# A change to a kernel

A Trainium2 kernel in raw Bass. Each change is traced through the code before it is run; then its result is given, and at the end why.

## The inputs

From the reference program:

~~~python
kernel_name = 'mk_conv_seq_d2_conv_nchw256_r2_78722a'
~~~

The reference program's inputs, by name, type and shape:

~~~text
x: float32 [16, 128, 32, 32]
L0_conv_ln1_g: float32 [128]
L0_conv_ln1_b: float32 [128]
L0_conv_qkv_w: float32 [384, 128]
L0_conv_qkv_b: float32 [384]
L0_conv_proj_w: float32 [128, 128]
L0_conv_proj_b: float32 [128]
L0_conv_rpb_table: float32 [225, 8]
L0_conv_ln2_g: float32 [128]
L0_conv_ln2_b: float32 [128]
L0_conv_w1: float32 [512, 128]
L0_conv_b1: float32 [512]
L0_conv_w2: float32 [128, 512]
L0_conv_b2: float32 [128]
L0_conv_rpi: int32 [64, 64]
L1_conv_in_w: float32 [128, 128, 1, 1]
L1_conv_in_b: float32 [128]
L1_conv_out_w: float32 [128, 128, 1, 1]
L1_conv_out_b: float32 [128]
L1_conv_dilh_w: float32 [128, 1, 1, 7]
L1_conv_dilv_w: float32 [128, 1, 7, 1]
L1_conv_pyr_w: float32 [4, 32, 4, 3, 3]
L1_conv_pyr_b: float32 [4, 32]
L1_conv_fuse_w: float32 [128, 1, 1, 1]
L1_conv_fuse_b: float32 [128]
L1_conv_dw11_w: float32 [128, 1, 1, 1]
L1_conv_dw11_b: float32 [128]
L1_conv_cr_w: float32 [3, 128, 1, 3, 3]
L1_conv_cr_b: float32 [3, 128]
L1_conv_batt_w1: float32 [16, 128, 1, 1]
L1_conv_batt_b1: float32 [16]
L1_conv_batt_w2: float32 [5, 16, 1, 1]
L1_conv_batt_b2: float32 [5]
L1_conv_conv_w: float32 [128, 128, 1, 1]
L1_conv_conv_b: float32 [128]
L1_conv_fac_w: float32 [128, 128, 1, 1]
L1_conv_fac_b: float32 [128]
L1_conv_fgm_w1: float32 [128, 128, 1, 1]
L1_conv_fgm_b1: float32 [128]
L1_conv_fgm_w2: float32 [128, 128, 1, 1]
L1_conv_fgm_b2: float32 [128]
L1_conv_fgm_alpha: float32 [128, 1, 1]
L1_conv_fgm_beta: float32 [128, 1, 1]
L1_conv_fgm_boost: float32 [128, 1, 1]
L1_conv_vis_w: float32 [1, 128, 3, 3]
L1_conv_vis_b: float32 [1]
L1_conv_base_weights: float32 [5]
~~~

## The kernel

This version passes the check below. Parts that the changes do not touch are left out, as marked.

~~~python
from contextlib import ExitStack
import numpy as np
import concourse.bass as bass
from concourse import mybir
F32 = mybir.dt.float32
I32 = mybir.dt.int32
ALU = mybir.AluOpType
ACT = mybir.ActivationFunctionType
AX = mybir.AxisListType
IMAGES, C, SIDE = 16, 128, 32
TOK = SIDE * SIDE
P = 128
CH = TOK // P
HALF = TOK // 2
WS, HEADS = 8, 8
WT = WS * WS
HD = C // HEADS
WIN = TOK // WT
PAIRS = WIN // 2
HP = HEADS // 2
VW = 2 * HD + 2
# ... lines 22 to 27 left out
GIVEN = {0: (22, 3), 1: (28, 2)}
# ... lines 29 to 102 left out
def swin_conv_kernel(nc, x, cols, rows, mats, cons, rel_index, out):
    with ExitStack() as ctx:
        def sb(name, *free, dt=F32):
            return ctx.enter_context(nc.sbuf_tensor(name, [P, *free], dt))
        def sem(name):
            return ctx.enter_context(nc.semaphore(name))
        cons_sb, cols_sb, mats_sb = sb("cons_sb", NCONS), sb("cols_sb", NCOLS), sb("mats_sb", NMATS)
        rows_sb = sb("rows_sb", NROWS)
        def con(name):
            at, width = CONS[name]
            return cons_sb[:, at:at + width]
        def col(name, k=0):
            return cols_sb[:, COLS[name][0] + k:COLS[name][0] + k + 1]
# ... lines 116 to 134 left out
        boost = sb("boost", CH, C)
        base = sb("base", ROUTES)
        half_vis_b = sb("half_vis_b", 1)
# ... lines 138 to 144 stand in the diff
        resT = sb("resT", CH, C)
# ... lines 146 to 152 stand in the diff
        score = sb("score", 3, HEADS, WT)
        probT = sb("probT", 2, HP, P)
        stats1, mv1, std1, rstd1 = sb("stats1", CH, 6), sb("mv1", CH, 2), sb("std1", CH), sb("rstd1", CH)
        shift1, shift2 = sb("shift1", CH), sb("shift2", CH)
        nT1 = sb("nT1", CH, C)
        stats2, mv2, std2, rstd2 = sb("stats2", CH, 6), sb("mv2", CH, 2), sb("std2", CH), sb("rstd2", CH)
        row_max = sb("row_max", 3, HEADS)
        inverse = sb("inverse", 2, HEADS)
        attn_tok = sb("attn_tok", 2, C)
        xm = sb("xm", TOK)
        act = sb("act", SIDE, SIDE)
        hor, ver, pyr = sb("hor", S1, S1), sb("ver", S1, S1), sb("pyr", S1, S1)
        hv, py = sb("hv", SIDE, SIDE), sb("py", SIDE, SIDE)
# ... lines 166 to 170 left out
        fa, fb, fc, fd, xe, xo = (fft[:, k] for k in range(6))
# ... lines 172 to 192 left out
        bank = [ctx.enter_context(nc.psum_tensor(f"bank{i}", [P, HALF], F32)) for i in range(8)]
# ... lines 194 to 208 left out
        rel_rows_sb = sem("rel_rows_sb")
        setup_dve = sem("setup_dve")
# ... lines 211 to 217 stand in the diff
        ln1_std = sem("ln1_std")
        ln1_inv = sem("ln1_inv")
        nT_sb = sem("nT_sb")
        res_sb = sem("res_sb")
        nT_ps = sem("nT_ps")
        nC_sb = sem("nC_sb")
# ... lines 224 to 228 left out
        v_ps = sem("v_ps")
        v_sb = sem("v_sb")
        s_ps = sem("s_ps")
        s_biased = sem("s_biased")
# ... lines 233 to 239 left out
        oT_sb = sem("oT_sb")
# ... lines 241 to 251 left out
        xm_sb = sem("xm_sb")
# ... lines 253 to 278 left out
        pyr_sb = sem("pyr_sb")
        pyr_stacked = sem("pyr_stacked")
        pyc_ps = sem("pyc_ps")
        py_sb = sem("py_sb")
        xe_sb = sem("xe_sb")
# ... lines 284 to 289 stand in the diff
        t_sb = sem("t_sb")
        r1_ps = sem("r1_ps")
        r1_sb = sem("r1_sb")
        w_ps = sem("w_ps")
        w_sb = sem("w_sb")
        r2_ps = sem("r2_ps")
        ge_sb = sem("ge_sb")
        go_sb = sem("go_sb")
# ... lines 298 to 301 left out
        ae_ps = sem("ae_ps")
        ae_sb = sem("ae_sb")
        ao_ps = sem("ao_ps")
        ao_sb = sem("ao_sb")
        te_ps = sem("te_ps")
        te_sb = sem("te_sb")
        to_ps = sem("to_ps")
        to_sb = sem("to_sb")
        be_ps = sem("be_ps")
        be_sb = sem("be_sb")
        bo_ps = sem("bo_ps")
# ... lines 313 to 324 left out
        def natural_windows(ap, a):
            return ap.rearrange("p (a r b s) -> p a b r s", a=4, r=WS, b=4)[:, a]
        def windows(ap, a):
            return ap[:, 256 * a:256 * a + 256].rearrange("p (b r s) -> p b r s", b=4, r=WS)
# ... lines 329 to 335 left out
        def _(sp):
            sp.dma_start(mats_sb[:], mats).then_inc(loaded, 16)
            sp.dma_start(cols_sb[:], cols).then_inc(loaded, 16)
            sp.dma_start(cons_sb[:], cons).then_inc(loaded, 16)
            sp.dma_start(rows_sb[:], rows.broadcast_to([P, NROWS])).then_inc(loaded, 16)
            sp.dma_start(x_in[:], x[0]).then_inc(x_loaded, 16)
            index = k_heads_flat[:, 0:WT * WT].bitcast(I32)
            low, high = slice(0, WT * WT // 2), slice(WT * WT // 2, WT * WT)
# ... lines 344 to 350 stand in the diff
            def spread_edge(n):
                sp.wait_ge(z_copied, n + 1)
                for k in range(2):
                    sp.dma_start(z_half(k), z_sb[32 * k:32 * k + 9].rearrange("p h w -> p (h w)"))\
                      .then_inc(z_out, 16)
                sp.wait_ge(z_out, 32 * n + 32)
                for y in range(3):
                    taps = bass.AP(z_dram, y * (3 * GRID1 + S1), [[S1, SIDE], [GRID1 + 1, 3], [1, SIDE]])
                    sp.dma_start(z_rows[0:SIDE, 3 * y:3 * y + 3], taps).then_inc(z_in, 16)
            def widen_edge(n):
                sp.wait_ge(edge_tanhed, n + 1)
                sp.dma_start(edge_dram[:], edge_rows[0:SIDE]).then_inc(edge_out, 16)
                sp.wait_ge(edge_out, 16 * n + 16)
                sp.dma_start(edge.rearrange("p h w -> p (h w)"), bass.AP(edge_dram, 0, [[0, P], [1, TOK]]))\
                  .then_inc(edge_sb, 16)
            def stack_pyramid(n):
                sp.wait_ge(pyr_sb, 2 * n + 2)
                sp.wait_ge(given_sb, 2 * n + 2)
# ... lines 369 to 371 left out
                for s in range(3):
                    part = slice(32 * s, 32 * s + 32)
                    for j in range(4):
                        own = flat[32 * j:32 * j + 32]
                        if j not in GIVEN:
                            sp.dma_start(pyr_stack[part, j, 0:end], own[:, s:s + end]).then_inc(pyr_stacked, 16)
                            continue
                        first, tile = GIVEN[j]
                        low = (1 + first) * S1
                        sp.dma_start(pyr_stack[part, j, 0:low - s], own[:, s:low]).then_inc(pyr_stacked, 16)
                        sp.dma_start(pyr_stack[part, j, low - s:end], given[32 * tile:32 * tile + 32, 0:end - low + s])\
                          .then_inc(pyr_stacked, 16)
            def store(n):
                sp.wait_ge(out_sb, 2 * n + 2)
                sp.dma_start(out[n], y_out[:]).then_inc(stored, 16)
            def spread_keys(i):
                sp.wait_ge(k_sb, 2 * i + 2)
                for h in range(HEADS):
                    part = slice(HD * h, HD * h + HD)
                    sp.dma_start(k_heads[part, h].rearrange("p w k -> p (w k)"), kC[part, :]).then_inc(kh_dma, 16)
            sp.wait_ge(z_zeroed, 1)
            for at in (0, 33 * S1):
                sp.dma_start(bass.AP(z_dram, at, [[GRID1, 9], [1, S1]]), z_sb[0:9, 0]).then_inc(z_rim, 16)
            sp.wait_ge(z_rim, 32)
            load(1)
            sp.wait_ge(zeroed, 1)
# ... lines 398 to 418 left out
            sp.wait_ge(stored, 16 * IMAGES)
        @block.tensor
        def _(pe):
            def turn4(dst, src, k):
                for c in range(4):
                    at = (4 * k + c) * P
                    last = pe.transpose(dst[:, c * P:(c + 1) * P], src[:, at:at + P], ident)
                return last
            def multiply4(dst, src, k, weights, first=None):
                for c in range(4):
                    at = (4 * k + c) * P
# ... lines 430 to 439 stand in the diff
            def key_products(i, k, b):
                pe.wait_ge(nC_sb, 2 * i + k + 1)
                pe.matmul(bank[b][:], w_qkv[:, C:2 * C], nC1[:, HALF * k:HALF * k + HALF],
                          start=True, stop=True).then_inc(k_ps, 1)
            def query_products(i, k, b):
                pe.wait_ge(nC_sb, 2 * i + k + 1)
                pe.matmul(bank[b][:], w_qkv[:, 0:C], nC1[:, HALF * k:HALF * k + HALF],
                          start=True, stop=True).then_inc(q_ps, 1)
            def v(i, k, b):
                wv = w_qkv[:, 2 * C:3 * C].rearrange("p (g e d) -> p e g d", g=HP, e=2)
                for w in range(8):
                    t = nC1[:, (8 * k + w) * WT:(8 * k + w + 1) * WT]
# ... lines 452 to 455 left out
            def scores(i, j):
# ... lines 457 to 459 left out
                else:
                    pe.wait_ge(s_biased, 8 * i + j)
                for e in range(2):
                    w = 2 * j + e
# ... lines 464 to 473 stand in the diff
                    last = pe.transpose(bank[0][:, g * P:(g + 1) * P],
                                        score[:, j % 3, 2 * g:2 * g + 2].rearrange("p h k -> p (h k)"), ident)
                last.then_inc(pT_ps, 1)
            def values(i, j):
                pe.wait_ge(pT_sb, 8 * i + j + 1)
                if j >= 2:
                    pe.wait_ge(oT_sb, 8 * i + j - 1)
                ps = bank[(1, 3)[j % 2]]
                for g in range(HP):
                    for e in range(2):
                        last = pe.matmul(ps[64 * e:64 * e + 64, VW * g:VW * g + VW],
                                         probT[:, j % 2, g, e * WT:(e + 1) * WT],
                                         v_pair[:, 2 * j + e, g].rearrange("p e d -> p (e d)"), start=True, stop=True)
                last.then_inc(o_ps, 1)
# ... lines 488 to 498 stand in the diff
                multiply4(bank[2 - 2 * k], attn_out, k, w_proj).then_inc(proj_ps, 1)
            def n2_transposes(i, k):
# ... lines 501 to 503 left out
                turn4(bank[1 - k], nT_flat, k).then_inc(n2T_ps, 1)
            def up(i, t):
# ... lines 506 to 509 left out
                elif t == 1:
                    pe.wait_ge(oT_sb, 8 * i + 8)
                elif t == 2:
# ... lines 513 to 561 left out
            def in_conv(n, fronts):
                for k in range(2):
                    pe.wait_ge(xm_sb, 2 * n + k + 1)
# ... lines 565 to 567 left out
            def gap_products(n):
                pe.wait_ge(gap_sb, n + 1)
                pe.wait_ge(v_sb, 2 * n + 2)
# ... lines 571 to 578 left out
            def edge_products(n):
                pe.wait_ge(act_sb, 2 * n + 2)
                pe.wait_ge(v_sb, 2 * n + 2)
# ... lines 582 to 597 left out
            def pyramid_pieces():
# ... lines 599 to 603 left out
                while any(chains):
                    tile = min((g for g in range(4) if chains[g]), key=lambda g: busy[g])
                    d, first, end, t = chains[tile].pop(0)
# ... lines 607 to 616 left out
            def pyramid(n, part):
                pe.wait_ge(act_sb, 2 * n + 2)
                pe.wait_ge(xm_sb, 2 * n + 2)
                begin, until = (PYR_TIME * PYR_PARTS[part + k] for k in range(2))
                for at, tile, d, first, t, y0, y1, x0, x1, low, final in PYR_PIECES:
# ... lines 622 to 624 left out
                    to = bank[4 if first == 0 else 5 if tile == d else 3].rearrange("p (h w) -> p h w", w=SIDE)
                    to = to[32 * tile:32 * tile + 32, y0 - first:y1 - first, x0:x1]
# ... lines 627 to 630 left out
                    elif final:
                        last.then_inc(pyr_high_ps, 1)
            def x2_conv(n):
                for k in range(2):
                    pe.wait_ge(z_copied, n + 1)
                    pe.wait_ge(out_sb, 2 * n)
# ... lines 637 to 646 stand in the diff
                    turn4(bank[6 + k], fb, k).then_inc(t_ps, 1)
            def part_products(dst, parts, k):
                for c in range(4):
                    for q in range(4):
                        a, r = divmod(4 * (4 * k + c) + q, 2)
                        at = SIDE * (r if a == 0 else a + 1)
                        last = pe.matmul(dst[32 * q:32 * q + 32, c * P:(c + 1) * P], parts[:, at:at + SIDE],
                                         w1_scaled[:], start=True, stop=True)
                return last
            def r_even(n):
                for k in range(2):
                    pe.wait_ge(xe_sb, n + 1)
                    pe.wait_ge(xs_sb, 2 * n + 2)
                    pe.wait_ge(h_sb, 2 * n + k + 1)
                    part_products(bank[4 + k], xe, k).then_inc(r1_ps, 1)
            def dft_columns(n):
                for k in range(2):
                    pe.wait_ge(t_sb, 2 * n + k + 1)
                    if k == 0:
                        pe.matmul(bank[6][:, 0:P], con("dft_w0"), fa[:, 0:P], start=True, stop=True)
                        last = pe.matmul(bank[6][:, P:4 * P], con("dft_w"), fa[:, P:4 * P], start=True, stop=True)
                    else:
                        last = pe.matmul(bank[7][:], con("dft_w"), fa[:, 4 * P:8 * P], start=True, stop=True)
                    last.then_inc(w_ps, 1)
            def r_odd(n):
                for k in range(2):
                    pe.wait_ge(xo_sb, n + 1)
# ... lines 674 to 687 stand in the diff
                    turn4(bank[6 + k], fa, k).then_inc(te_ps, 1)
            def turn_odd(n):
                for k in range(2):
# ... lines 691 to 703 stand in the diff
                    pe.matmul(bank[6 + k][:], mat("out"), relu[:, HALF * k:HALF * k + HALF],
                              start=True, stop=True).then_inc(out_ps, 1)
            def conv_early(n, j):
                if j == 1:
                    pyramid(n, 4)
                elif j == 2:
                    dft_rows(n)
                elif j == 3:
                    r_even(n)
                elif j == 5:
                    inverse_even(n)
                elif j == 6:
                    turn_even(n)
                elif j == 7:
                    last_even(n)
            def conv_late(n, j):
                if j == 0:
                    pyramid(n, 3)
                elif j == 1:
                    x2_conv(n)
                elif j == 2:
                    turn_spectrum(n)
                elif j == 3:
                    dft_columns(n)
                elif j == 4:
                    r_odd(n)
                elif j == 5:
# ... lines 731 to 758 stand in the diff
                mlp(i, None, f)
            def both(n, i, f, late):
# ... lines 761 to 763 left out
                edge_products(n)
# ... lines 765 to 777 stand in the diff
                        pe.wait_ge(z_copied, n + 1)
# ... lines 779 to 796 stand in the diff
                n2_transposes(i, 0)
# ... lines 798 to 830 left out
            def bias_rows(half):
                pe.wait_ge(onehot_ready, 2 * half + 2)
# ... lines 833 to 838 left out
            def bias_turns(half):
                pe.wait_ge(rel_rows_sb, half + 1)
                pe.wait_ge(xT_sb, 2)
# ... lines 842 to 871 left out
        def _(dve):
            dve.memset(ones[:], 1.0)
            dve.memset(eps[:], LN_EPS)
            def norm_stats(source, stats, mv, done, chunks=range(CH)):
# ... lines 876 to 880 left out
                last.then_inc(done, 1)
            def invert(mv, std, rstd, shift, done, part):
                dve.reciprocal(rstd[:, part], std[:, part])
                dve.drain()
                dve.scalar_tensor_tensor(shift[:, part], mv[:, part, 0], -1.0, rstd[:, part], ALU.mult, ALU.mult)\
                   .then_inc(done, 1)
            def norm1_stats(i, k):
                dve.wait_ge(xT_sb, 2 * i + k + 1)
                norm_stats(lambda c: xT[:, c], stats1, mv1, ln1_var, range(4 * k, 4 * k + 4))
# ... lines 890 to 892 left out
            def bias_max(i, j):
# ... lines 894 to 896 left out
                dve.tensor_tensor(score[:, j % 3].rearrange("p h k -> p (h k)"), bank[2][:], rel_bias[:],
                                  ALU.add).then_inc(s_biased, 1)
# ... lines 899 to 904 left out
            def scale_values(i, j):
                dve.wait_ge(o_ps, 8 * i + j + 1)
                ps = bank[(1, 3)[j % 2]][:, 0:HP * VW].rearrange("p (h d) -> p h d", d=HD + 1)
# ... lines 908 to 912 left out
            def residual_stats(i, k):
                dve.wait_ge(proj_ps, 2 * i + k + 1)
                dve.wait_ge(res_sb, i + 1)
# ... lines 916 to 993 left out
            def taps(n, which):
                for t in which:
                    a, k = divmod(t, 9)
                    src = (hor, ver)[a][:, k // 3:k // 3 + SIDE, k % 3:k % 3 + SIDE]
# ... lines 998 to 1005 left out
            def r_even_bias(n):
                for k in range(2):
                    dve.wait_ge(r1_ps, 2 * n + k + 1)
                    dve.tensor_tensor(fc[:, HALF * k:HALF * k + HALF].rearrange("p (g c) -> p g c", g=4),
                                      bank[4 + k].rearrange("p (g c) -> p g c", g=4),
                                      two_b1[:].unsqueeze(1).broadcast_to([P, 4, C]), ALU.add).then_inc(r1_sb, 1)
            def boosted(n):
# ... lines 1013 to 1017 left out
                last.then_inc(w_sb, 1)
                dve.drain()
                dve.tensor_tensor(fb[0:1, 0:C], fb[0:1, 0:C], dc_b2[0:1], ALU.add).then_inc(w_sb, 1)
            def even_product(n):
                dve.drain()
                dve.tensor_tensor(fc, fc, fb, ALU.mult).then_inc(ge_sb, 1)
            def odd_product(n):
                dve.drain()
                for k in range(2):
                    h = slice(HALF * k, HALF * k + HALF)
                    dve.wait_ge(r2_ps, 2 * n + k + 1)
                    dve.tensor_tensor(fd[:, h], bank[4 + k][:], fb[:, h], ALU.mult).then_inc(go_sb, 1)
# ... lines 1030 to 1043 left out
            def mix_pyramid(n):
                dve.drain()
                dve.tensor_tensor(py[:], py[:], grid(xm[:]), ALU.add).then_inc(pyramid_mixed, 1)
# ... lines 1047 to 1050 left out
            def square_sum(n):
                dve.wait_ge(be_sb, 2 * n + 2)
                dve.wait_ge(bo_sb, 2 * n + 2)
                dve.tensor_tensor(fa, fa, fb, ALU.add).then_inc(sq_sb, 1)
# ... lines 1055 to 1061 left out
            def conv_slot(n, j):
                if j == 0:
                    odd_part(n)
                elif j == 1:
                    mix_input(n)
                    sum_edge(n)
                elif j == 2:
                    mix_magnitudes(n)
                elif j == 3:
                    r_even_bias(n)
                elif j == 4:
                    boosted(n)
                    even_product(n)
                elif j == 5:
                    odd_product(n)
# ... lines 1077 to 1082 stand in the diff
                    if j + 2 < PAIRS:
# ... lines 1084 to 1091 stand in the diff
                norm1(f)
            def both(n, i, f, late):
                bias_max(i, 0)
                if late is not None:
# ... lines 1096 to 1098 left out
                if late is not None:
                    add_magnitude(late)
                attention_vectors(n)
                if late is not None:
# ... lines 1103 to 1108 left out
                odd_part(n)
                for j in range(1, PAIRS):
# ... lines 1111 to 1116 stand in the diff
                        r_even_bias(n)
                    if j + 2 < PAIRS:
                        bias_max(i, j + 2)
                    if j == 1:
                        sum_edge(n)
# ... lines 1122 to 1129 stand in the diff
                taps(n, range(SLOT_TAPS[PAIRS], SLOT_TAPS[PAIRS + 1]))
# ... lines 1131 to 1138 stand in the diff
                gate_pyramid(n)
                mix_pyramid(n)
# ... lines 1141 to 1177 left out
            def onehot(half):
                part = slice(half * WT * WT // 2, (half + 1) * WT * WT // 2)
# ... lines 1180 to 1190 left out
            for half in range(2):
                dve.wait_ge(rel_ps, half + 1)
# ... lines 1193 to 1217 left out
            for half in range(2):
                for u in range(2):
                    dve.wait_ge(rel_ps, 3 + 2 * half + u)
                    of = rel_banks[2 * half + u].rearrange("p (r g h) -> p h g r", r=4, g=4)
                    dve.tensor_copy(to[:, half, u], of[:, 0:HEADS])
            dve.drain()
            dve.sem_inc(setup_dve, 1)
# ... lines 1225 to 1229 left out
            conv_only(IMAGES - 1)
        @block.scalar
# ... lines 1232 to 1245 stand in the diff
                act_.wait_ge(ln1_var, 2 * i + 2)
                act_.activation(std1[:], mv1[:, :, 1], ACT.Sqrt, bias=eps[:]).then_inc(ln1_std, 1)
            def deviation2(i, k):
                act_.wait_ge(ln2_var, 2 * i + k + 1)
                act_.activation(std2[:, 4 * k:4 * k + 4], mv2[:, 4 * k:4 * k + 4, 1], ACT.Sqrt, bias=eps[:])\
                    .then_inc(ln2_std, 1)
            def normalise(dst, source, rstd, shift, chunks, done):
                for c in chunks:
                    last = act_.activation(dst[:, c], source[:, c], ACT.Identity, bias=shift[:, c:c + 1],
                                           scale=rstd[:, c:c + 1])
                last.then_inc(done, 1)
            def normalise1(i):
                act_.wait_ge(ln1_inv, i + 1)
                for k in range(2):
                    normalise(nT1, xT, rstd1, shift1, range(4 * k, 4 * k + 4), nT_sb)
# ... lines 1261 to 1263 left out
            def copy(dst, src):
                return act_.activation(dst, src, ACT.Copy)
            def half(ap, k):
# ... lines 1267 to 1279 stand in the diff
                act_.wait_ge(k_ps, 2 * i + k + 1)
                act_.wait_ge(kh_dma, 16 * HEADS * i)
                act_.activation(kC[:, HALF * k:HALF * k + HALF], bank[b][:], ACT.Identity, bias=fold_b[:, 1:2])\
                    .then_inc(k_sb, 1)
            def v_copy(i, k, b):
                act_.wait_ge(v_ps, 2 * i + k + 1)
                for e in range(2):
                    dst = v_pair[64 * e:64 * e + 64, 8 * k:8 * k + 8, :, e, 0:HD].rearrange("p w g d -> p (w g) d")
                    src = bank[b][64 * e:64 * e + 64, :].rearrange("p (w d) -> p w d", d=HD)
                    last = act_.activation(dst, src, ACT.Copy)
                last.then_inc(v_sb, 1)
# ... lines 1291 to 1294 left out
            def prob_copy(i, j):
                act_.wait_ge(pT_ps, 8 * i + j + 1)
                act_.activation(probT[:, j % 2].rearrange("p g t -> p (g t)"), bank[0][:], ACT.Copy)\
# ... lines 1298 to 1305 stand in the diff
                    k, m = divmod(t, FC)
                    act_.wait_ge(up_ps, 8 * i + t + 1)
                    act_.activation(hidden[:, m, HALF * k:HALF * k + HALF], bank[(2, 3, 1, 0, 2, 3, 1, 2)[t]][:],
                                    ACT.Gelu, bias=fold_b[:, 3 + m:4 + m]).then_inc(up_sb, 1)
                    if f is not None:
                        if t == 3:
                            normalise1(f)
                        elif t == 5:
                            n_copy(f, 0, 4)
                            n_copy(f, 1, 5)
                        elif t == 6:
                            keys(f, 0, 6)
                            keys(f, 1, 7)
                        elif t == 7:
# ... lines 1320 to 1336 left out
            def edge_products_copy(n):
                act_.wait_ge(z_ps, n + 1)
                act_.wait_ge(z_out, 32 * n)
                act_.activation(z_sb[0:64, :, 1:1 + SIDE], bank[7][0:64].rearrange("p (h w) -> p h w", w=SIDE),
                                ACT.Copy).then_inc(z_copied, 1)
# ... lines 1342 to 1347 left out
            def edge_tanh(n):
                act_.wait_ge(edge_summed, n + 1)
                act_.wait_ge(edge_out, 16 * n)
                act_.activation(edge_rows[0:SIDE], edge_sum[0:SIDE], ACT.Tanh, bias=half_vis_b[0:SIDE], scale=0.5)\
                    .then_inc(edge_tanhed, 1)
            def edge_cuts(n):
# ... lines 1354 to 1356 left out
                act_.activation(edge_cut[:], edge[:], ACT.Identity, bias=mix[:, 2, 1:2], scale=mix[:, 2, 0:1])\
                    .then_inc(cut_sb, 1)
            def first_tap(n):
                act_.wait_ge(axis_sb, 2 * n + 1)
                act_.wait_ge(cw_sb, n + 1)
                act_.activation(hv[:], hor[:, 0:SIDE, 0:SIDE], ACT.Identity, bias=hv_bias[:], scale=mix[:, 0, 0:1])\
                    .then_inc(tap_sb, 1)
            def swin_out(i, k):
# ... lines 1365 to 1374 stand in the diff
                act_.activation(pyr[:, 1 + 16 * k:17 + 16 * k, 1:1 + SIDE],
                                bank[4 + k].rearrange("p (h w) -> p h w", w=SIDE), ACT.Identity, bias=fuse_bias[:],
                                scale=col("fuse_w")).then_inc(pyr_sb, 1)
            def given_copy(n):
                act_.wait_ge(pyr_high_ps, 4 * n + 4)
                for first, tile in GIVEN.values():
                    part, count = slice(32 * tile, 32 * tile + 32), SIDE - first
                    act_.activation(pyr_given[part, 0:count, 1:1 + SIDE],
                                    bank[3][part, 0:count * SIDE].rearrange("p (h w) -> p h w", w=SIDE), ACT.Identity,
                                    bias=given_bias[part], scale=col("given_w")[part]).then_inc(given_sb, 1)
            def other_order(dst, k):
# ... lines 1386 to 1393 stand in the diff
                    copy(half(fa, k), bank[6 + k][:]).then_inc(x2_sb, 1)
# ... lines 1395 to 1401 stand in the diff
                    copy(half(fa, k), bank[6 + k][:]).then_inc(t_sb, 1)
# ... lines 1403 to 1414 stand in the diff
                    copy(half(fc, k), bank[6 + k][:]).then_inc(te_sb, 1)
            def turn_odd_copy(n):
                for k in range(2):
                    act_.wait_ge(to_ps, 2 * n + k + 1)
                    copy(half(fd, k), bank[4 + k][:]).then_inc(to_sb, 1)
            def square_even(n):
                for k in range(2):
                    act_.wait_ge(be_ps, 2 * n + k + 1)
                    square(fa, bank[6 + k], k).then_inc(be_sb, 1)
            def square_odd(n):
                for k in range(2):
                    act_.wait_ge(bo_ps, 2 * n + k + 1)
                    square(fb, bank[4 + k], k).then_inc(bo_sb, 1)
            def magnitude(n):
                act_.wait_ge(sq_sb, n + 1)
                act_.activation(fa, fa, ACT.Sqrt).then_inc(mag_sb, 1)
            def rectify(n):
                act_.wait_ge(mixed_sb, n + 1)
                act_.activation(grid(relu), hv[:], ACT.Relu, bias=mix[:, 3, 1:2]).then_inc(relu_sb, 1)
            def out_copy(n):
                for k in range(2):
                    act_.wait_ge(out_ps, 2 * n + k + 1)
                    act_.wait_ge(stored, 16 * n)
                    act_.activation(y_out[:, HALF * k:HALF * k + HALF], bank[6 + k][:], ACT.Identity,
                                    bias=col("out_b")).then_inc(out_sb, 1)
# ... lines 1440 to 1453 left out
            def conv_late(n, j):
# ... lines 1455 to 1458 left out
                elif j == 2:
                    spectrum_turn_copy(n)
                elif j == 5:
                    inverse_odd_copy(n)
                elif j == 6:
                    turn_odd_copy(n)
                    edge_cuts(n)
# ... lines 1466 to 1483 stand in the diff
                deviation2(i, 1)
                normalise2(i, 1)
# ... lines 1486 to 1488 left out
            def both(n, i, f, late):
                in_gelu(n)
                magnitudes(n)
# ... lines 1492 to 1497 stand in the diff
                route_exponent(n)
                for j in range(PAIRS):
# ... lines 1500 to 1502 left out
                        value_copy(i, j - 2)
# ... lines 1504 to 1521 stand in the diff
                normalise2(i, 1)
                n2_copy(i, 0)
                magnitude(n)
                if f is not None:
# ... lines 1526 to 1528 left out
            def conv_only(n):
# ... lines 1530 to 1540 left out
                square_odd(n)
# ... lines 1542 to 1548 stand in the diff
            normalise1(0)
# ... lines 1550 to 1566 left out
        def _(pool):
            pool.memset(z_sb[:], 0.0)
            pool.drain()
            pool.sem_inc(z_zeroed, 1)
# ... lines 1571 to 1582 left out
            pool.sem_inc(zeroed, 1)
            pool.wait_ge(setup_dve, 1)
            def residual_in(i):
                pool.wait_ge(xT_sb, 2 * i + 2)
                pool.sem_inc(pool_turns)
                pool.wait_ge(x1_sb, 2 * i)
                pool.sem_inc(pool_turns)
                pool.tensor_tensor(resT[:], xT[:], proj_shift[:].unsqueeze(1).broadcast_to([P, CH, C]), ALU.add)\
                    .then_inc(res_sb, 1)
# ... lines 1592 to 1594 left out
            def axis_conv(n, a, offsets):
                dst, name = ((hor, "dilh"), (ver, "dilv"))[a]
                body = dst[:, 1:1 + SIDE, 1:1 + SIDE]
                for off in offsets:
                    weight = col(name, off // AXIS_DIL + mid)
                    if off == 0:
                        pool.wait_ge(act_sb, 2 * n + 2)
                        pool.sem_inc(pool_turns)
                        pool.wait_ge(hv_sb, n)
                        pool.sem_inc(pool_turns)
# ... lines 1605 to 1607 left out
                    if a == 0:
                        part = (slice(None), slice(None), slice(lo, hi))
                        of = act_in[:, :, lo + off:hi + off]
                    else:
                        part = (slice(None), slice(lo, hi))
# ... lines 1613 to 1714 left out
~~~

## The check

Each version is built for the chip and then run in the instruction-level simulator with its race detector on. The run must end, and the outputs must be finite and agree with the reference within bounds. A version can fail by a data race, a semaphore race, a deadlock, NaN or inf, wrong values, a read of memory that it has not written, or a refusal by the build. The simulator fills memory that was never written with NaN and refuses most reads of bytes that still belong to an earlier tile.

## Change 1, to the kernel above

~~~diff
--- before.py
+++ after.py
@@ -138,7 +138,6 @@
         dc_b2 = sb("dc_b2", P)
         tiny = sb("tiny", 8)
         x_in = sb("x_in", TOK)
-        xw = sb("xw", TOK)
         attn_out = sb("attn_out", TOK)
         nC1 = attn_out
         x1T = sb("x1T", CH, C)
@@ -146,7 +145,7 @@
         nT = sb("nT", CH, C)
         nC = sb("nC", TOK)
         qC, kC = sb("qC", TOK), sb("kC", TOK)
-        xT = qC.rearrange("p (c d) -> p c d", c=CH)
+        xT = sb("xT", CH, C)
         k_heads = sb("k_heads", HEADS, WIN, WT)
         k_heads_flat = k_heads.rearrange("p h w k -> p (h w k)")
         v_pair = sb("v_pair", WIN, HP, 2, HD + 1)
@@ -211,7 +210,6 @@
         x_loaded = sem("x_loaded")
         stored = sem("stored")
         pool_turns = sem("pool_turns")
-        xw_ready = sem("xw_ready")
         xT_ps = sem("xT_ps")
         xT_sb = sem("xT_sb")
         ln1_var = sem("ln1_var")
@@ -284,6 +282,7 @@
         xo_sb = sem("xo_sb")
         x2_ps = sem("x2_ps")
         x2_sb = sem("x2_sb")
+        pe_turns = sem("pe_turns")
         h_ps = sem("h_ps")
         h_sb = sem("h_sb")
         t_ps = sem("t_ps")
@@ -344,7 +343,7 @@
             sp.dma_start(index[:, low], rel_index[:, low].broadcast_to([P, WT * WT // 2])).then_inc(index_low, 16)
             sp.dma_start(index[:, high], rel_index[:, high].broadcast_to([P, WT * WT // 2])).then_inc(index_high, 16)
             def load(i):
-                sp.wait_ge(xw_ready, i)
+                sp.wait_ge(xT_ps, 2 * i)
                 sp.dma_start(x_in[:], x[i]).then_inc(x_loaded, 16)
             def z_half(k):
                 return bass.AP(z_dram, S1 * (1 + 16 * k), [[GRID1, 9], [1, 16 * S1]])
@@ -430,10 +429,21 @@
                     rhs = first if first is not None and at == 0 else weights
                     last = pe.matmul(dst[:, c * P:(c + 1) * P], src[:, at:at + P], rhs, start=True, stop=True)
                 return last
+            def multiply_tiles(first_bank, src, weights, done, first=None):
+                pe.sem_inc(pe_turns)
+                for c in range(CH):
+                    for q in range(2):
+                        part = slice(64 * q, 64 * q + 64)
+                        rhs = (first if first is not None and c == 0 else weights)[part, part]
+                        for m in range(2):
+                            last = pe.matmul(bank[first_bank + q][64 * m:64 * m + 64, 64 * c:64 * c + 64],
+                                             src[part, c * P + 64 * m:c * P + 64 * m + 64], rhs, start=True, stop=True)
+                        if c == CH - 1:
+                            last.then_inc(done, 1)
             nT_flat, nT1_flat = nT[:].rearrange("p c d -> p (c d)"), nT1[:].rearrange("p c d -> p (c d)")
             def x_transposes(i, k, b):
-                pe.wait_ge(xw_ready, i + 1)
-                turn4(bank[b], xw, k).then_inc(xT_ps, 1)
+                pe.wait_ge(x_loaded, 16 * i + 16)
+                turn4(bank[b], x_in, k).then_inc(xT_ps, 1)
             def n_transposes(i, k, b):
                 pe.wait_ge(nT_sb, 2 * i + k + 1)
                 turn4(bank[b], nT1_flat, k).then_inc(nT_ps, 1)
@@ -464,10 +474,12 @@
                     last = pe.matmul(bank[2][64 * e:64 * e + 64, :], qC[:, w * WT:(w + 1) * WT],
                                      k_heads[:, :, w], start=True, stop=True)
                 last.then_inc(s_ps, 1)
-            def prob_transposes(i, j):
+            def prob_transposes(i, j, f):
                 pe.wait_ge(s_exp, 8 * i + j + 1)
                 if j == 0:
                     pe.wait_ge(v_sb, 2 * i + 2)
+                    if f is not None:
+                        pe.wait_ge(xT_sb, 2 * f + 2)
                 else:
                     pe.wait_ge(pT_sb, 8 * i + j)
                 for g in range(HP):
@@ -488,11 +500,9 @@
             def value_turn(i, j):
                 pe.wait_ge(o_scaled, 8 * i + j + 1)
                 pe.transpose(bank[(1, 3)[j % 2]][:, 3 * P:4 * P], attn_tok[:, j % 2], ident).then_inc(oT_ps, 1)
-            def project(i, k, f=None):
+            def project(i, k):
                 pe.wait_ge(oT_sb, 8 * i + 4 * k + 4)
-                if k == 0 and f is not None:
-                    pe.wait_ge(xT_sb, 2 * f + 1)
-                elif k == 0:
+                if k == 0:
                     pe.wait_ge(s_biased, 8 * i + 8)
                 else:
                     pe.wait_ge(pT_sb, 8 * i + 8)
@@ -637,10 +647,9 @@
                     pe.wait_ge(xs_sb, 2 * n + 1)
                     multiply4(bank[6 + k], xs, k, w2_scaled[:]).then_inc(x2_ps, 1)
             def dft_rows(n):
-                for k in range(2):
-                    pe.wait_ge(x2_sb, 2 * n + k + 1)
-                    pe.wait_ge(pyr_sb, 2 * n + k + 1)
-                    multiply4(bank[4 + k], fa, k, con("dft_h")).then_inc(h_ps, 1)
+                pe.wait_ge(x2_sb, 2 * n + 2)
+                pe.wait_ge(pyr_sb, 2 * n + 2)
+                multiply_tiles(4, fa, con("dft_h"), h_ps)
             def turn_spectrum(n):
                 for k in range(2):
                     pe.wait_ge(h_sb, 2 * n + 2)
@@ -674,14 +683,12 @@
                     pe.wait_ge(r1_sb, 2 * n + k + 1)
                     part_products(bank[4 + k], xo, k).then_inc(r2_ps, 1)
             def inverse_even(n):
-                for k in range(2):
-                    pe.wait_ge(ge_sb, n + 1)
-                    pe.wait_ge(w_sb, 2 * n + 2)
-                    multiply4(bank[6 + k], fc, k, con("even"), con("even0")).then_inc(ae_ps, 1)
+                pe.wait_ge(ge_sb, n + 1)
+                pe.wait_ge(w_sb, 2 * n + 2)
+                multiply_tiles(6, fc, con("even"), ae_ps, con("even0"))
             def inverse_odd(n):
-                for k in range(2):
-                    pe.wait_ge(go_sb, 2 * n + k + 1)
-                    multiply4(bank[4 + k], fd, k, con("odd"), con("odd0")).then_inc(ao_ps, 1)
+                pe.wait_ge(go_sb, 2 * n + 2)
+                multiply_tiles(4, fd, con("odd"), ao_ps, con("odd0"))
             def turn_even(n):
                 for k in range(2):
                     pe.wait_ge(ae_sb, 2 * n + 2)
@@ -691,13 +698,11 @@
                     pe.wait_ge(ao_sb, 2 * n + 2)
                     turn4(bank[4 + k], fb, k).then_inc(to_ps, 1)
             def last_even(n):
-                for k in range(2):
-                    pe.wait_ge(te_sb, 2 * n + k + 1)
-                    multiply4(bank[6 + k], fc, k, con("idft_h")).then_inc(be_ps, 1)
+                pe.wait_ge(te_sb, 2 * n + 2)
+                multiply_tiles(6, fc, con("idft_h"), be_ps)
             def last_odd(n):
-                for k in range(2):
-                    pe.wait_ge(to_sb, 2 * n + k + 1)
-                    multiply4(bank[4 + k], fd, k, con("idft_h")).then_inc(bo_ps, 1)
+                pe.wait_ge(to_sb, 2 * n + 2)
+                multiply_tiles(4, fd, con("idft_h"), bo_ps)
             def out_conv(n):
                 for k in range(2):
                     pe.wait_ge(relu_sb, n + 1)
@@ -731,28 +736,22 @@
                     inverse_odd(n)
                 elif j == 6:
                     turn_odd(n)
-            def next_turns(i, f, k):
-                if k == 0:
-                    pe.wait_ge(s_biased, 8 * i + 8)
-                else:
-                    pe.wait_ge(oT_sb, 8 * i + 7)
-                x_transposes(f, k, 2 - k)
             def swin_rest(i, f):
                 scores(i, 0)
                 scores(i, 1)
+                pe.wait_ge(v_sb, 2 * i + 2)
+                x_transposes(f, 0, 0)
+                x_transposes(f, 1, 1)
                 for j in range(PAIRS):
                     if j + 2 < PAIRS:
                         scores(i, j + 2)
-                    prob_transposes(i, j)
+                    prob_transposes(i, j, f)
                     if j >= 2:
                         value_turn(i, j - 2)
-                    if j == 6:
-                        next_turns(i, f, 0)
                     values(i, j)
                 value_turn(i, 6)
-                project(i, 0, f)
+                project(i, 0)
                 value_turn(i, 7)
-                next_turns(i, f, 1)
                 project(i, 1)
                 n2_transposes(i, 0)
                 n2_transposes(i, 1)
@@ -765,13 +764,16 @@
                 pyramid(n, 0)
                 gap_products(n)
                 pyramid(n, 1)
+                if f is not None:
+                    x_transposes(f, 0, 0)
+                    x_transposes(f, 1, 1)
                 mid_products(n)
                 pyramid(n, 2)
                 for j in range(PAIRS):
                     conv_early(n, j)
                     if j + 2 < PAIRS:
                         scores(i, j + 2)
-                    prob_transposes(i, j)
+                    prob_transposes(i, j, f)
                     if j >= 2:
                         value_turn(i, j - 2)
                     if j == 0 and late is not None:
@@ -779,18 +781,14 @@
                         pe.wait_ge(xs_sb, 2 * n + 1)
                         out_conv(late)
                     conv_late(n, j)
-                    if j == 6 and f is not None:
-                        next_turns(i, f, 0)
-                    elif j == 7:
-                        project(i, 0, f)
+                    if j == 7:
+                        project(i, 0)
                     if j == 1:
                         pe.wait_ge(given_sb, 2 * n + 2)
                     values(i, j)
                 value_turn(i, 6)
                 last_odd(n)
                 value_turn(i, 7)
-                if f is not None:
-                    next_turns(i, f, 1)
                 project(i, 1)
                 pyramid_conv(n, 0)
                 pyramid_conv(n, 1)
@@ -1077,6 +1075,8 @@
             def swin_rest(i, f):
                 bias_max(i, 0)
                 bias_max(i, 1)
+                norm1_stats(f, 0)
+                norm1_stats(f, 1)
                 for j in range(PAIRS):
                     if j > 0:
                         scale_values(i, j - 1)
@@ -1084,8 +1084,6 @@
                         bias_max(i, j + 2)
                 scale_values(i, 7)
                 residual_stats(i, 0)
-                norm1_stats(f, 0)
-                norm1_stats(f, 1)
                 norm2(i, 0)
                 residual_stats(i, 1)
                 norm2(i, 1)
@@ -1111,6 +1109,8 @@
                     if j in (4, 5):
                         conv_slot(n, j)
                     scale_values(i, j - 1)
+                    if j in (1, 2) and f is not None:
+                        norm1_stats(f, j - 1)
                     if j == 1:
                         mix_input(n)
                     elif j == 3:
@@ -1122,8 +1122,6 @@
                     elif j == 2:
                         mix_magnitudes(n)
                     taps(n, range(SLOT_TAPS[j], SLOT_TAPS[j + 1]))
-                if f is not None:
-                    norm1_stats(f, 0)
                 scale_values(i, 7)
                 residual_stats(i, 0)
                 norm2(i, 0)
@@ -1131,8 +1129,6 @@
                 residual_stats(i, 1)
                 norm2(i, 1)
                 square_sum(n)
-                if f is not None:
-                    norm1_stats(f, 1)
                 taps(n, range(SLOT_TAPS[PAIRS + 1], SLOT_TAPS[PAIRS + 2]))
                 if f is not None:
                     norm1(f)
@@ -1232,14 +1228,9 @@
         def _(act_):
             act_.wait_ge(setup_z, 1)
             act_.activation(base[:], base[:], ACT.Exp).then_inc(setup_exp, 1)
-            def to_windows(i):
-                act_.wait_ge(x_loaded, 16 * i + 16)
-                act_.wait_ge(xT_ps, 2 * i)
-                for a in range(4):
-                    last = act_.activation(windows(xw[:], a), natural_windows(x_in[:], a), ACT.Copy)
-                last.then_inc(xw_ready, 1)
             def x_copy(i, k, b):
                 act_.wait_ge(xT_ps, 2 * i + k + 1)
+                act_.wait_ge(res_sb, i)
                 act_.activation(xT[:, 4 * k:4 * k + 4].rearrange("p c d -> p (c d)"), bank[b][:], ACT.Copy)\
                     .then_inc(xT_sb, 1)
             def deviation1(i):
@@ -1267,13 +1258,16 @@
                 return ap[:, HALF * k:HALF * k + HALF]
             def n_copy(i, k, b):
                 act_.wait_ge(nT_ps, 2 * i + k + 1)
-                copy(half(nC1, k), bank[b][:]).then_inc(nC_sb, 1)
+                for a in range(2):
+                    last = act_.activation(windows(nC1, 2 * k + a),
+                                           bank[b][:, 256 * a:256 * a + 256].rearrange("p (r b s) -> p b r s", r=WS, b=4),
+                                           ACT.Copy)
+                last.then_inc(nC_sb, 1)
             def n2_copy(i, k):
                 act_.wait_ge(n2T_ps, 2 * i + k + 1)
                 copy(half(nC, k), bank[1 - k][:]).then_inc(n2C_sb, 1)
             def queries(i, k, b):
                 act_.wait_ge(q_ps, 2 * i + k + 1)
-                act_.wait_ge(res_sb, i + 1)
                 act_.activation(qC[:, HALF * k:HALF * k + HALF], bank[b][:], ACT.Identity, bias=fold_b[:, 0:1])\
                     .then_inc(q_sb, 1)
             def keys(i, k, b):
@@ -1298,8 +1292,9 @@
                     .then_inc(pT_sb, 1)
             def value_copy(i, j):
                 act_.wait_ge(oT_ps, 8 * i + j + 1)
-                act_.activation(attn_out[:, P * j:P * j + P], bank[(1, 3)[j % 2]][:, 3 * P:4 * P], ACT.Copy)\
-                    .then_inc(oT_sb, 1)
+                act_.activation(natural_windows(attn_out, j // 2)[:, 2 * (j % 2):2 * (j % 2) + 2],
+                                bank[(1, 3)[j % 2]][:, 3 * P:4 * P].rearrange("p (b r s) -> p b r s", b=2, r=WS),
+                                ACT.Copy).then_inc(oT_sb, 1)
             def mlp_gelu(i, f):
                 act_.activation(first_gelu[:], ones[:, 0:1], ACT.Gelu)
                 for t in range(2 * FC):
@@ -1365,10 +1360,7 @@
                 act_.wait_ge(down_ps, 2 * i + k + 1)
                 act_.wait_ge(in_ps, 2 * i)
                 act_.wait_ge(pyramid_mixed, i)
-                for a in range(2):
-                    last = act_.activation(natural_windows(xm[:], 2 * k + a), windows(bank[(0, 3)[k]][:], a),
-                                           ACT.Identity, bias=col("b2"))
-                last.then_inc(xm_sb, 1)
+                act_.activation(half(xm, k), bank[(0, 3)[k]][:], ACT.Identity, bias=col("b2")).then_inc(xm_sb, 1)
             def pyr_copy(n, k):
                 act_.wait_ge((pyr_low_ps, pyr_high_ps)[k], 4 * n + 4)
                 act_.wait_ge(pyr_stacked, 16 * 18 * n)
@@ -1386,8 +1378,13 @@
                 return dst.rearrange("c (a b) -> c b a", b=SIDE)[:, 16 * k:16 * k + 16]
             def rows_of(ps):
                 return ps.rearrange("c (b a) -> c b a", a=SIDE)
+            def other_tile(dst, q):
+                return dst.rearrange("c (a g q l) -> c g q l a", g=CH, q=2, l=2)[:, :, q]
+            def tile_rows(ps):
+                return ps.rearrange("c (g l a) -> c g l a", l=2, a=SIDE)
             def square(dst, ps, k):
-                return act_.activation(half(dst, k), ps[:], ACT.Square)
+                return act_.activation(dst.rearrange("c (g q r) -> c g q r", q=2, r=64)[:, :, k],
+                                       ps.rearrange("c (g r) -> c g r", r=64), ACT.Square)
             def x2_copy(n):
                 for k in range(2):
                     act_.wait_ge(x2_ps, 2 * n + k + 1)
@@ -1395,7 +1392,7 @@
             def row_spectrum_copy(n):
                 for k in range(2):
                     act_.wait_ge(h_ps, 2 * n + k + 1)
-                    copy(other_order(fb, k), rows_of(bank[4 + k])).then_inc(h_sb, 1)
+                    copy(other_tile(fb, k), tile_rows(bank[4 + k])).then_inc(h_sb, 1)
             def spectrum_turn_copy(n):
                 for k in range(2):
                     act_.wait_ge(t_ps, 2 * n + k + 1)
@@ -1403,12 +1400,12 @@
             def inverse_even_copy(n):
                 for k in range(2):
                     act_.wait_ge(ae_ps, 2 * n + k + 1)
-                    copy(other_order(fa, k), rows_of(bank[6 + k])).then_inc(ae_sb, 1)
+                    copy(other_tile(fa, k), tile_rows(bank[6 + k])).then_inc(ae_sb, 1)
             def inverse_odd_copy(n):
                 act_.wait_ge(go_sb, 2 * n + 2)
                 for k in range(2):
                     act_.wait_ge(ao_ps, 2 * n + k + 1)
-                    copy(other_order(fb, k), rows_of(bank[4 + k])).then_inc(ao_sb, 1)
+                    copy(other_tile(fb, k), tile_rows(bank[4 + k])).then_inc(ao_sb, 1)
             def turn_even_copy(n):
                 for k in range(2):
                     act_.wait_ge(te_ps, 2 * n + k + 1)
@@ -1466,18 +1463,16 @@
             def swin_rest(i, f):
                 exponent(i, 0)
                 exponent(i, 1)
-                to_windows(f)
+                x_copy(f, 0, 0)
+                x_copy(f, 1, 1)
                 for j in range(PAIRS):
                     prob_copy(i, j)
                     if j >= 2:
                         value_copy(i, j - 2)
-                    if j == 6:
-                        x_copy(f, 0, 2)
                     if j + 2 < PAIRS:
                         exponent(i, j + 2)
                 value_copy(i, 6)
                 value_copy(i, 7)
-                x_copy(f, 1, 1)
                 deviation2(i, 0)
                 normalise2(i, 0)
                 deviation1(f)
@@ -1492,6 +1487,9 @@
                 edge_products_copy(n)
                 exponent(i, 0)
                 exponent(i, 1)
+                if f is not None:
+                    x_copy(f, 0, 0)
+                    x_copy(f, 1, 1)
                 route_tanh(n)
                 if late is not None:
                     rectify(late)
@@ -1504,18 +1502,11 @@
                     if j == 0 and late is not None:
                         out_copy(late)
                     conv_late(n, j)
-                    if f is not None:
-                        if j == 3:
-                            to_windows(f)
-                        elif j == 6:
-                            x_copy(f, 0, 2)
                     if j + 2 < PAIRS:
                         exponent(i, j + 2)
                 value_copy(i, 6)
                 square_odd(n)
                 value_copy(i, 7)
-                if f is not None:
-                    x_copy(f, 1, 1)
                 deviation2(i, 0)
                 normalise2(i, 0)
                 deviation2(i, 1)
@@ -1542,7 +1533,6 @@
                 magnitude(n)
                 rectify(n)
                 out_copy(n)
-            to_windows(0)
             for k in range(2):
                 x_copy(0, k, k)
             deviation1(0)
~~~

### Trace

**Step 1. The hunks.**
- `xw` goes (4 KiB per partition); `xT` stops aliasing `qC` and becomes its own 4 KiB buffer.
- `xw_ready` goes and `pe_turns` comes, so the semaphore count is unchanged.
- `load(i)` waits `xT_ps >= 2i`; `x_transposes` reads `x_in` behind `x_loaded`.
- `multiply_tiles` is new: 64x64 products into banks `first_bank + q`. It serves `dft_rows`, `inverse_even`, `inverse_odd`, `last_even` and `last_odd`.
- `prob_transposes(i, 0, f)` gains a wait on `xT_sb`; `project` loses its one.
- The transposes of `f` move early, from banks 2 and 1 to banks 0 and 1. `x_copy` and `norm1_stats` move with them.
- `x_copy` gains `res_sb >= i`; `queries` loses `res_sb >= i + 1`.
- Window reordering moves to `n_copy` and `value_copy`; `swin_out` becomes a plain half.
- `other_tile`, `tile_rows` and a new `square` evacuate the tiled banks.

**Step 2. Token order.** Does the natural order stay consistent? `n_copy` reads 256 bank columns as `(r b s)` and writes `windows(nC1, 2k+a)` as `(b r s)`. 256 natural tokens are 8 rows of 4x8, so window b receives its 64 tokens. `value_copy` for j=0 writes a=0, b=0..1; j=3 writes a=1, b=2..3; j=7 writes a=3, b=2..3. Its source is two 64-token windows, matching `b=2`. `project(i, 0)` reads natural tokens 0..511, which are a=0 and 1, thus j=0..3, and waits `oT_sb >= 8i + 4`. Residual, norms and `xm` are then all natural, so `half(xm, k)` is the right destination. The permuted operands have three free dimensions, the number the old window copies used. Both sides agree.

**Step 3. Tiled products.** Take q=1, c=7, m=1: the stationary operand is `src[64:128, 960:1024]`, the moving one is `weights[64:128, 64:128]`, and the output is bank first+1, partitions 64..127, columns 448..511. Contraction starts at partition 64 in both operands, and starts 0 and 64 are legal tile positions. 64 fp32 columns fit a bank.

Can row tiles meet in one bank? The Trainium skill's PSUM page says different row tiles may not access one bank at once. Here q picks both row tile and bank, so they never share one; m picks disjoint partitions of that bank. Every product has `start=True, stop=True`, so nothing accumulates and cleared bits cost nothing.

**Step 4. Are the dropped off-diagonal blocks zero?** The constants are left out. A 128-token chunk is four rows of 32. `part_products` uses `divmod(4 * (4 * k + c) + q, 2)`, which puts the two parts of a complex frequency in adjacent rows: rows 0,1 and rows 2,3 of a chunk. A row transform works inside 32; a column transform mixing such a pair works inside 64. Both fit the 64 blocks. `first` is used at c=0 for both q, the same chunk the old `at == 0` chose. Nothing printed contradicts it, though the matrices themselves are unseen.

**Step 5. Evacuation.** Bank column 64g + 32l + a holds row 4g + 2q + l. `other_tile` gives destination a*32 + 4g + 2q + l, which is the old transposed order. For g=7, q=1, l=1, that is row 31. `square` writes g*128 + 64q + r, again the natural position. All 1024 columns are covered by k=0 and 1.

**Step 6. Bank ordering of the tiled products.** Both banks are now touched at once, so both earlier readers must be finished. `dft_rows` waits `pyr_sb >= 2n + 2`; `inverse_even` waits `w_sb >= 2n + 2` and `ge_sb`; `inverse_odd` waits `go_sb >= 2n + 2`, after both `odd_product` reads of banks 4 and 5; `last_even` and `last_odd` wait both copies. The q=0 increment is issued after every q=0 product, and the TensorE page says matmuls complete in program order. ACT then reads bank 4 while TensorE may still write bank 5. `r_even` still waits `h_sb >= 2n + k + 1` for bank 4 + k, whose reader is copy k. `pe_turns` has no waiter, so its increments can satisfy nothing wrongly.

**Step 7. `x_in` and `xT` lifetimes.** `load(1)` waits `xT_ps >= 2`, both transposes of image 0; `load(15)` waits 30. So no load overwrites `x_in` under a read. `x_copy(f)` overwrites `xT` of f-1: the Pool reader is covered by `res_sb >= f`, the DVE readers by `ln1_var` in `deviation1`, and `normalise1` by the `nT_ps` wait in `n_copy`, since `n_transposes` waited `nT_sb`. `queries` now writes a `qC` that Pool never reads; earlier `scores` precede `query_products` on TensorE.

Does the new `res_sb` wait deadlock? It needs `residual_in(i)`, the event that `queries(i)` needed before. The queries of i precede `exponent(i, 0)`, so Pool was already able to reach it. For f=1, `residual_in(0)` needs only `xT_sb >= 2` and `x1_sb >= 0`.

**Step 8. Banks 0 and 1 in the early transposes.** `swin_rest` waits `v_sb >= 2i + 2` explicitly. `both` has no such line beside the new transposes: is an earlier reader of bank 0 or 1 open? With n = i - 1, the `v_sb` wait of `gap_products` is only for `v_sb >= 2n + 2`, which says nothing about v of i. However `edge_products` waits `act_sb >= 2n + 2`. That comes from `in_gelu(n)`, at the start of ACT's `both`, behind the previous step's copies on a FIFO engine. `swin_out(n, 0)`, reader of bank 0, is also behind `xm_sb`, which `in_conv` awaits. The exact ACT tail of `mlp` and the banks of `gap_products` and `mid_products` are left out.

Afterwards, `prob_transposes(i, 0, f)` waits `xT_sb >= 2f + 2` before writing bank 0; `values(i, 0)` in bank 1 follows it on TensorE. `project(i, 0)` no longer shares bank 2 with x, and `s_biased >= 8i + 8` closes the score readers.

**Step 9. Progress.** In `both`, ACT reaches `x_copy(f)` after `exponent(i, 1)`, and TensorE issues the transposes before `mid_products`, so `route_tanh` behind the copies is not needed by them. `norm1_stats(f, 0)` at j=1 and `(f, 1)` at j=2 follow copies ACT issued before its loop. In `swin_rest`, DVE runs both `bias_max` calls before the stats, so ACT's exponents can finish. The position of later `load` calls is unseen; their new condition comes from an earlier event than the transposes of the next image.

**Step 10. Space.** Minus 4 KiB and plus 4 KiB; no growth.

**Step 11. Forecast.** No fault follows from the printed lines. The riskiest new access is the write of banks 0 and 1 in `both`, closed ahead by `act_sb >= 2n + 2` with ACT's queue order and behind by `pe.wait_ge(xT_sb, 2 * f + 2)`. The remaining doubt is a race there through unseen bank choices, then unseen matrix blocks. A pass is expected.

Verdict before the run: it passes the check (chance of passing: 80 in 100).

### Result

The version passed the check.

## Why change 1 passed

A near version failed with a data race:

~~~text
PsumBankConflict: PSUM bank conflict (core 0): PE WRITE(bank0) and the earlier Activation READ(bank0) both use PSUM bank 0, partitions 0-31, and nothing orders them: the earlier instruction is Activation instruction #21 and engine PE is only synchronized with Activation instructions through #20.
Prior Instruction I-4631 : ACT Activation wait:S[v_ps]>=1 out=[dt.float32@v_pair_set:[[2176, 64], [34, 32], [1, 16]]] in=[dt.float32@bank0_set:[[512, 64], [1, 512]], 0, 1, 0] func=ActivationFunctionType.Copy 
[cut]
~~~

From that version to this one:

~~~diff
--- before.py
+++ after.py
@@ -740,4 +740,5 @@
                 scores(i, 0)
                 scores(i, 1)
+                pe.wait_ge(v_sb, 2 * i + 2)
                 x_transposes(f, 0, 0)
                 x_transposes(f, 1, 1)
~~~

The easiest place to break was bank 0 in `swin_rest`. The change moves `x_transposes(f, 0, 0)` ahead of the loop, so TensorE writes bank 0 soon after `scores(i, 1)`. The last reader of that bank is `v_copy`, which copies the value products out on ACT.

Before the change, the first bank 0 writer in that block was `prob_transposes(i, 0)`, whose `pe.wait_ge(v_sb, 2 * i + 2)` covered the reader. The moved transposes run before that wait, so it no longer protects them. The line that does is the added `pe.wait_ge(v_sb, 2 * i + 2)` directly in front of them.

The near version differs by exactly that line. Its message names PE WRITE(bank0) against the Activation READ(bank0) of I-4631. That instruction waits `S[v_ps]>=1`, writes `v_pair_set` and uses `Copy` over 64 partitions, which is `v_copy` with k=0, e=0 of image 0. PE was synchronized only through Activation #20, and the read is #21. The writing instruction is not printed; likely it is `x_transposes(f, 0, 0)`.

The rule comes from the message, and the Trainium skill's PSUM page agrees: two engines on one bank and quadrant must be ordered. In `both`, no such line stands beside the transposes; the order there likely follows from `act_sb >= 2n + 2` and ACT's FIFO queue.

On a chip. No chip run of this version is shown, and a pass in the simulator leaves that open.

The trace in hindsight. Step 8 decided it: it asked for open readers of banks 0 and 1 and named the `v_sb >= 2i + 2` wait in `swin_rest`, the line the near version lacks. It gave that wait one sentence and did not name `v_copy` as the reader. 

Steps 4 and 8 rested on left-out lines: the constant matrices, the body of `in_gelu`, the tail of ACT's `mlp`, and the banks of `gap_products` and `mid_products`. The pass settles, for the simulator only, that the dropped blocks do no harm to the checked values and that the transposes in `both` are ordered. Step 9's unseen `load` calls also cause no deadlock in that run.

To carry over. When a PSUM write is moved earlier on TensorE, check whether the wait that covered the bank's last reader now comes after the write, in each block that received the moved call.
